# A change to a kernel

A Trainium2 kernel in raw Bass. Each change is traced through the code before it is run; then its result is given, and at the end why.

## The inputs

From the reference program:

~~~python
kernel_name = 'mk_gnn_ffn_d4_gnn_r16_c83fb4'
~~~

The reference program's inputs, by name, type and shape:

~~~text
x: float32 [3125, 256]
src: int32 [50000]
dst: int32 [50000]
edge_attr_256: float32 [50000, 256]
L0_gnn_W: float32 [256, 256]
L0_gnn_b: float32 [256]
L0_ffn_Wr: float32 [256, 8]
L0_ffn_W1s: float32 [256, 1024]
L0_ffn_b1s: float32 [1024]
L0_ffn_W2s: float32 [1024, 256]
L0_ffn_b2s: float32 [256]
L0_ffn_W1p: float32 [8, 256, 1024]
L0_ffn_b1p: float32 [8, 1024]
L0_ffn_W2p: float32 [8, 1024, 256]
L0_ffn_b2p: float32 [8, 256]
L1_gnn_W1: float32 [256, 512]
L1_gnn_b1: float32 [512]
L1_gnn_bn_gamma: float32 [512]
L1_gnn_bn_beta: float32 [512]
L1_gnn_W2: float32 [512, 256]
L1_gnn_b2: float32 [256]
L1_gnn_ln_w: float32 [256]
L1_gnn_ln_b: float32 [256]
L1_gnn_gn_w: float32 [256]
L1_gnn_gn_b: float32 [256]
L1_gnn_gn_ms: float32 [256]
L1_ffn_router_w: float32 [32, 256]
L1_ffn_router_b: float32 [32]
L1_ffn_W1: float32 [32, 256, 64]
L1_ffn_b1: float32 [32, 64]
L1_ffn_W2: float32 [32, 64, 256]
L1_ffn_b2: float32 [32, 256]
L2_gnn_W_s: float32 [256, 256]
L2_gnn_W_t: float32 [256, 256]
L2_gnn_W_attn: float32 [1, 256]
L2_gnn_W_fc: float32 [256, 256]
L2_gnn_b_fc: float32 [256]
L2_ffn_gate_w: float32 [256, 16]
L2_ffn_gate_b: float32 [16]
L2_ffn_w1: float32 [16, 256, 512]
L2_ffn_b1: float32 [16, 512]
L2_ffn_w2: float32 [16, 512, 256]
L2_ffn_b2: float32 [16, 256]
L2_ffn_gamma: float32 [256]
L2_ffn_beta: float32 [256]
L3_gnn_W: float32 [256, 256]
L3_gnn_attn_l: float32 [4, 64]
L3_gnn_attn_r: float32 [4, 64]
L3_ffn_W_fx: float32 [256, 512]
L3_ffn_b_fx: float32 [512]
L3_ffn_W_x: float32 [256, 512]
L3_ffn_b_x: float32 [512]
L3_ffn_W_slice: float32 [64, 64]
L3_ffn_b_slice: float32 [64]
L3_ffn_W_q: float32 [64, 64]
L3_ffn_W_k: float32 [64, 64]
L3_ffn_W_v: float32 [64, 64]
L3_ffn_W_out: float32 [512, 256]
L3_ffn_b_out: float32 [256]
L3_ffn_temperature: float32 [1, 8, 1, 1]
~~~

## The kernel

This version passes the check below. Parts that the changes do not touch are left out, as marked.

~~~python
from contextlib import ExitStack
import numpy as np
import concourse.bass as bass
import concourse.mybir as mybir
F32 = mybir.dt.float32
I32 = mybir.dt.int32
U32 = mybir.dt.uint32
BF16 = mybir.dt.bfloat16
F16 = mybir.dt.float16
ALU = mybir.AluOpType
ACT = mybir.ActivationFunctionType
AXX = mybir.AxisListType.X
ENG = mybir.EngineType
N = 3125
D = 256
T = 25
PT = 125
# ... lines 18 to 27 left out
    def n(self, count):
        assert 0 < count <= self.total, (count, self.total)
        return self.sem, self.base + count * self.step
# ... lines 31 to 43 left out
    def n(self, k):
        return self.marks[k % len(self.marks)].n(k // len(self.marks) + 1)
# ... lines 46 to 55 left out
class Kit:
    def __init__(self, nc, ctx, a, out):
# ... lines 58 to 62 left out
        self.bank = [ctx.enter_context(nc.psum_tensor(f"bank{i}", [128, 512], F32)) for i in range(8)]
        self.met = self.semaphore("met")
        self.own_v = Own(self.semaphore("own_v"))
# ... lines 66 to 71 left out
        self.ident = self.cst[:, 0:128]
        self.tri = self.cst[:, 128:256]
        self.ones = self.cst[:, 256:384]
        self.iota = self.cst[:, 384:512]
# ... lines 76 to 78 left out
        self.X = sb("X", [PT, T * D])
# ... lines 80 to 95 left out
        self.mv = sb("mv", [128, T * 2])
        self.sd = sb("sd", [128, T])
        self.rs = sb("rs", [128, T])
# ... lines 99 to 125 left out
    def g(self, cols, dt=F32):
        o = self.g_at
        self.g_at += cols
        assert self.g_at <= self.g_size, self.g_at
        x = self.small[:, o:o + cols]
        return x if dt is F32 else x.bitcast(dt)
    def mark(self, total, step=1, keep=False, kind="sig"):
        spare = self.spare[kind]
        phys = spare.pop(0) if spare and not keep else [self.semaphore(kind), 0]
        m = Mark(phys[0], phys[1], total, step)
        phys[1] += total * step
        if not keep:
            self.open.append((kind, phys))
        self.every.append(m)
        return m
# ... lines 141 to 160 left out
    def xt(self, t):
        return self.X[:, t * D:(t + 1) * D]
    def values(self, etype, ap, hi):
        _, vals = self.nc.values_load_multi_w_load_instructions(
            ap, engines=(etype,), min_val=0, max_val=hi,
            skip_runtime_bounds_check_because="tile numbers are sums of comparisons, bounded by the shapes")
# ... lines 167 to 175 left out
    def __init__(self, K, etype, table, hi, length=EP):
        self.K, self.etype, self.table, self.hi, self.length = K, etype, table, hi, length
# ... lines 178 to 181 left out
def ln_tile(K, v, t, src, last=None):
    v.bn_stats(K.st[0:PT, 6 * t:6 * t + 6], src).then_inc(*K.own_v.up)
    v.wait_ge(*K.own_v.all)
    v.bn_aggr(K.mv[0:PT, 2 * t:2 * t + 2], K.st[0:PT, 6 * t:6 * t + 6]).then_inc(*(last or K.own_v).up)
class LnStats:
    def __init__(self, K, fresh=False):
        self.K = K
        self.var, self.root = (K.mark(1) if fresh else None), K.mark(1)
    def scalar(self, a):
        K = self.K
# ... lines 192 to 194 left out
        a.activation(K.sd[0:PT, :], var, ACT.Sqrt, bias=K.epsT[0:PT, 0:1]).then_inc(*self.root.up)
    def vector(self, v):
        K = self.K
        v.wait_ge(*self.root.n(1))
        v.reciprocal(K.rs[0:PT, :], K.sd[0:PT, :]).then_inc(*K.own_v.up)
        v.wait_ge(*K.own_v.all)
def ln_apply(K, v, t, o, src=None):
    return v.tensor_scalar(o, K.xt(t) if src is None else src, K.mv[0:PT, 2 * t:2 * t + 1], K.rs[0:PT, t:t + 1],
                           ALU.subtract, ALU.mult)
class Group:
    def __init__(self, K, n, C, TP, wt, al, slot, row):
        self.K, self.n, self.C, self.TP, self.wt, self.slot, self.row = K, n, C, TP, wt, slot, row
# ... lines 207 to 213 left out
    def vector(self, v, val):
        K, n, C, TP, own = self.K, self.n, self.C, self.TP, self.K.own_v
# ... lines 216 to 221 left out
        v.tensor_tensor(ohv, val.unsqueeze(1).broadcast_to([PT, n, C]), K.iota[0:PT, 0:n].unsqueeze(2).broadcast_to([PT, n, C]),
                        ALU.is_equal).then_inc(*own.up)
# ... lines 224 to 253 left out
        v.tensor_tensor(scv, scv, off[0:PT, 0:n].unsqueeze(2).broadcast_to([PT, n, C]), ALU.add).then_inc(*own.up)
# ... lines 255 to 274 left out
        if n * TP <= n * C:
            ge = sc[:, 0:n * TP].rearrange("p (k i) -> p k i", i=n)
            v.wait_ge(*own.all)
            v.tensor_tensor(ge, K.iotaT[:, 0:TP].unsqueeze(2).broadcast_to([128, TP, n]),
                            tbe[:, 0:n].unsqueeze(1).broadcast_to([128, TP, n]), ALU.is_ge).then_inc(*own.up)
# ... lines 280 to 290 left out
        K, n, b = self.K, self.n, self.K.bank[7]
# ... lines 292 to 296 left out
        self.K, self.oh, self.sc, self.x = K, oh, sc, x
# ... lines 298 to 307 left out
        own = self.K.own_v
# ... lines 309 to 338 left out
        own, b = self.K.own_v, self.K.bank[7]
# ... lines 340 to 362 left out
        own = self.K.own_v
# ... lines 364 to 377 left out
        K = self.K
# ... lines 379 to 381 left out
class Sort:
# ... lines 383 to 385 left out
        self.K = K
# ... lines 387 to 417 left out
        K, a = self.K, self.K.a
# ... lines 419 to 430 left out
        K = self.K
# ... lines 432 to 441 left out
    def vector(self, v, edges):
        K, own, r = self.K, self.K.own_v, self.rank
# ... lines 444 to 474 left out
        for c in range(EC):
            if c >= 6:
                v.wait_ge(*self.deg.n(c - 5))
            v.tensor_scalar(self.ohl[c % 6][:, 0:PT], self.iota16[:, 0:PT], r.lf[:, c:c + 1], None, ALU.is_equal).then_inc(*self.oneh.up)
# ... lines 479 to 497 left out
        for e in range(self.NP):
# ... lines 499 to 503 left out
            v.tensor_scalar(self.pl[e % 4][1], self.iota16[:, 0:128], r.pf[:, c:c + 1], self.hi[:, c:c + 1],
                            ALU.is_equal, ALU.mult).then_inc(*self.place.up)
            if e == 12:
                edges.vector(v)
            if e % 10 == 5:
                t = e // 10
                if t < T:
                    if t >= 2:
                        v.wait_ge(*self.flipped.n(t - 1))
                    ln_apply(K, v, t, self.xn[t % 2][0:PT, :]).then_inc(*self.normed.up)
# ... lines 514 to 530 left out
    def tensor(self, p):
        K = self.K
# ... lines 533 to 539 left out
        for e in range(self.NP):
# ... lines 541 to 544 left out
            if e % 10 == 7 and e // 10 < T:
# ... lines 546 to 550 left out
                p.transpose(K.bank[2 + t % 2][:, 128:128 + PT], self.xn[t % 2][0:PT, 128:256], K.ident[0:PT, 0:PT]).then_inc(*self.flipped.up)
# ... lines 552 to 559 left out
    def scalar(self, a):
        K = self.K
# ... lines 562 to 565 left out
        a.activation(self.degs[0:PT, 0:T], K.bank[6][0:PT, 0:T], ACT.Sqrt, bias=K.ones[0:PT, 0:1]).then_inc(*self.root_d.up)
        a.wait_ge(*self.ready.n(1))
        for i in range(T + 1):
# ... lines 569 to 573 left out
            if i >= 1:
                t = i - 1
                a.wait_ge(*self.product.n(t + 1))
                a.activation(self.acc[0:PT, t * D:(t + 1) * D], K.bank[4 + t % 2][0:PT, 0:D], ACT.Copy, scale=K.dis[0:PT, t:t + 1]).then_inc(*self.stored.up)
    def gpsimd(self, g):
        K = self.K
# ... lines 580 to 592 left out
        self.K, self.sort = K, sort
# ... lines 594 to 598 left out
        K = self.K
# ... lines 600 to 603 left out
        K, own, r = self.K, self.K.own_v, self.rank
# ... lines 605 to 651 left out
        self.K, self.sort = K, sort
# ... lines 653 to 655 left out
        K = self.K
# ... lines 657 to 668 left out
class EdgeRows:
# ... lines 670 to 672 left out
        self.K, self.sort = K, sort
# ... lines 674 to 684 left out
        K, own, r = self.K, self.K.own_v, self.sort.rank
# ... lines 686 to 706 left out
    def sync_last(self, s):
        s.wait_ge(*self.cleared.n(1))
        s.dma_start(self.K.eaS[128 * EC:128 * NTE, :].rearrange("(k p) d -> p k d", p=128),
                    self.zero.unsqueeze(1).broadcast_to([128, NTE - EC, D])).then_inc(*self.last.up)
    def blanks(self, g):
        K = self.K
# ... lines 713 to 720 left out
        K = self.K
# ... lines 722 to 727 left out
        K = self.K
# ... lines 729 to 741 left out
class Project:
    def __init__(self, K, n_stores, fresh=False):
        self.K = K
# ... lines 745 to 749 left out
    def normalize(self, v, t):
        if t >= 2:
            v.wait_ge(*self.flipped.n(t - 1))
        ln_apply(self.K, v, t, self.xn[t % 2][0:PT, :]).then_inc(*self.normed.up)
    def transpose(self, p, t):
        K = self.K
        p.wait_ge(*self.normed.n(t + 1))
        if t >= 2:
            p.wait_ge(*self.turned.n(t - 1))
        p.transpose(K.bank[t % 2][:, 0:PT], self.xn[t % 2][0:PT, 0:128], K.ident[0:PT, 0:PT])
        p.transpose(K.bank[t % 2][:, 128:128 + PT], self.xn[t % 2][0:PT, 128:256], K.ident[0:PT, 0:PT]).then_inc(*self.flipped.up)
# ... lines 761 to 775 left out
class EdgeSum:
    RG, RO, LAG = 8, 4, 3
    def __init__(self, K, acc, edge_rows=None, beside=None):
        self.K, self.acc, self.edge_rows, self.beside = K, acc, edge_rows, beside
# ... lines 780 to 788 left out
        K = self.K
# ... lines 790 to 801 left out
    def vector(self, v):
        K, acc = self.K, self.acc
        at = Offsets(K, ENG.DVE, K.wiD, 24 * 256)
        for i in range(1, NTE + self.LAG):
            if i <= NTE:
# ... lines 807 to 809 left out
                v.tensor_scalar(self.oh[k % self.RO][:, 0:PT], K.iota[:, 0:PT], K.locD[:, k:k + 1], None, ALU.is_equal).then_inc(*self.oneh.up)
# ... lines 811 to 843 left out
class L0Out:
    def __init__(self, K, acc, t_b):
        self.K, self.acc, self.t_b = K, acc, t_b
    def vector(self, v):
        K, own = self.K, self.K.own_v
        v.wait_ge(*self.t_b)
        for t in range(T):
# ... lines 851 to 853 left out
            v.scalar_tensor_tensor(out=K.xt(t), in0=at, scalar=0.0, in1=K.xt(t), op0=ALU.max, op1=ALU.add).then_inc(*own.up)
            v.wait_ge(*own.all)
            ln_tile(K, v, t, K.xt(t))
class Moe:
    def __init__(self, K, layer, E, top, F, NT, key, router, rbias, ecols, shared=False, post=None, side=None):
        self.K, self.layer, self.E, self.top, self.F, self.NT, self.ecols, self.shared = K, layer, E, top, F, NT, ecols, shared
        self.key, self.router, self.rbias, self.post, self.side = key, router, rbias, post, side
        g = K.g
        self.hc, self.nch, self.w2off, self.C = min(128, F), (F + 127) // 128, 2 * F, T * top
        C = self.C
        K.w_at, K.g_at = 0, 0
        self.w2 = self.nch * D
        self.RW, self.LH, self.LS, self.RT = (6, 2, 4, 3) if self.nch == 1 else (3, 1, 3, 3)
        self.w2s = K.W(E * self.w2)
# ... lines 868 to 871 left out
        self.n_w = (E + self.step - 1) // self.step
        self.every = max(1, (T - 1) // self.n_w)
        self.rw, self.rb, self.b1, self.b2 = g(2 * E), g(E), g(E * self.nch), g(D)
        self.t_rw, self.t_rb, self.t_b1, self.t_b2 = K.ticket(), K.ticket(), K.ticket(), K.ticket()
        if shared:
            self.b1s = g(8)
            self.t_ws, self.t_b1s, self.t_wb = K.ticket(), K.ticket(), K.ticket()
        self.weights = K.dma(self.n_w, keep=True)
        self.ch, self.wA, self.wB = g(C), g(T), g(T)
        self.wt = g(64)
# ... lines 882 to 887 stand in the diff
        self.xT = [g(256) for _ in range(2)]
        self.lg = g(T * E)
        self.HALF = 13
        if shared:
            self.hsh = [g(8 * 128) for _ in range(2)]
            self.ysh = g(D)
# ... lines 894 to 899 left out
        K.g_at = kept[1]
        self.group = Group(K, E, C, 64, self.wt, g, self.si[0:PT, :], self.ri[0:PT, :])
# ... lines 902 to 905 left out
        if top == 2:
            self.gap, self.ratio = K.mark(1), K.mark(1)
        K.close()
        K.g_at = kept[1]
# ... lines 910 to 919 left out
        self.e_flip, self.e_turn, self.e_bias = K.mark(NT), K.mark(NT), K.mark(NT)
        self.e_hid, self.e_act = ([K.mark(NT) for _ in range(self.nh)] for _ in range(2))
        self.e_y, self.e_yc = K.mark(NT), K.mark(NT)
        self.y_out = K.ring(self.RY2, NT)
        K.close()
# ... lines 925 to 937 stand in the diff
        if layer == 2:
# ... lines 939 to 944 stand in the diff
        load(s, self.t_rw, self.rw, a[self.router])
        load(s, self.t_rb, self.rb[0:PT, :], a[self.rbias])
        if self.shared:
            load(s, self.t_ws, self.ws, a["L0_ws"])
            load(s, self.t_b1s, self.b1s, a["L0_b1s"])
            load(s, self.t_wb, K.wb[:, :], a["L0_b2s"])
        load(s, self.t_b1, self.b1[0:self.hc, :], a[self.key + "b1"])
        load(s, self.t_b2, self.b2[0:E, :], a[self.key + "b2"])
        for t in range(T):
            s.wait_ge(*self.normed.n(t + 1))
            i = t // self.every
            if t % self.every == min(1, self.every - 1) and i < self.n_w:
                lo, hi = i * self.step, min((i + 1) * self.step, E)
# ... lines 958 to 965 left out
    def scores_vector(self, v):
        K, E = self.K, self.E
# ... lines 968 to 970 left out
        for i in range(T + 3):
            if i < T:
# ... lines 973 to 975 left out
                ln_apply(K, v, i, self.xn[i % 4][0:PT, :]).then_inc(*self.normed.up)
            if i >= 3 and self.shared:
# ... lines 978 to 982 left out
                v.tensor_tensor(K.xt(t), K.xt(t), self.ysh[0:PT, :], ALU.add).then_inc(*K.own_v.up)
# ... lines 984 to 986 left out
    def choose(self, v, lo, hi):
        K, E, own = self.K, self.E, self.K.own_v
        n = hi - lo
        lg = self.lg[0:PT, lo * E:hi * E].rearrange("p (t e) -> p t e", e=E)
# ... lines 991 to 993 left out
        v.tensor_tensor(lg, K.bank[6 + (lo > 0)][0:PT, 0:n * E].rearrange("p (t e) -> p t e", e=E),
                        self.rb[0:PT, :].unsqueeze(1).broadcast_to([PT, n, E]), ALU.add).then_inc(*own.up)
        v.wait_ge(*own.all)
        for t in range(lo, hi):
            v.max(out=self.m8[0:PT, 8 * t:8 * t + 8], in_=self.lg[0:PT, t * E:(t + 1) * E]).then_inc(*own.up)
        v.wait_ge(*own.all)
        for t in range(lo, hi):
            v.max_index(out=self.i8[0:PT, 8 * t:8 * t + 8], in_max=self.m8[0:PT, 8 * t:8 * t + 8],
                        in_values=self.lg[0:PT, t * E:(t + 1) * E]).then_inc(*own.up)
        v.wait_ge(*own.all)
    def scores_flip(self, p, t):
        K = self.K
# ... lines 1006 to 1008 left out
        p.transpose(K.bank[t % 2][:, 0:PT], self.xn[t % 4][0:PT, 0:128], K.ident[0:PT, 0:PT])
        p.transpose(K.bank[t % 2][:, 128:128 + PT], self.xn[t % 4][0:PT, 128:256], K.ident[0:PT, 0:PT]).then_inc(*self.flipped.up)
    def scores_tensor(self, p):
        K, E, F = self.K, self.E, self.F
# ... lines 1013 to 1016 left out
        for t in range(T + 1):
            if t < T:
# ... lines 1019 to 1030 left out
                at = t % self.HALF * E
# ... lines 1032 to 1047 left out
        K = self.K
# ... lines 1049 to 1065 left out
    def scores_gelu(self, a, t, hf):
# ... lines 1067 to 1069 left out
        for j in range(4):
            f = 4 * hf + j
            ins = a.activation(self.hsh[t % 2][:, f * 128:f * 128 + PT], self.K.bank[3 + hf][:, j * 128:j * 128 + PT], ACT.Gelu, bias=self.b1s[:, f:f + 1])
        ins.then_inc(*self.gelu[hf].up)
    def group_vector(self, v):
        K, own, top, E = self.K, self.K.own_v, self.top, self.E
        m83 = self.m8[0:PT, :].rearrange("p (t c) -> p t c", c=8)
        i83 = self.i8[0:PT, :].rearrange("p (t c) -> p t c", c=8)
        wA, wB, tmpf = self.wA[0:PT, :], self.wB[0:PT, :], self.tmpf
        v.tensor_copy(self.ch[0:PT, :].rearrange("p (t k) -> p t k", k=top), i83[:, :, 0:top]).then_inc(*own.up)
        if top == 2:
            v.tensor_tensor(wA, m83[:, :, 1], m83[:, :, 0], ALU.subtract).then_inc(*self.gap.up)
        v.tensor_copy(self.iota16, K.iota).then_inc(*own.up)
        v.memset(self.si, 0).then_inc(*own.up)
        if top == 2:
            v.wait_ge(*self.ratio.n(1))
            v.tensor_scalar(wA, wB, 1.0, None, ALU.add).then_inc(*own.up)
            v.wait_ge(*own.all)
            v.reciprocal(wA, wA).then_inc(*own.up)
            v.wait_ge(*own.all)
            v.tensor_tensor(wB, wB, wA, ALU.mult).then_inc(*own.up)
        self.group.vector(v, self.ch[0:PT, :])
        pf, kf = self.group.pf, self.group.kf
        for c in range(self.C):
# ... lines 1094 to 1096 left out
            v.tensor_scalar(self.ohp[c % 4][0:PT, :], self.iota16[0:PT, :], pf[0:PT, c:c + 1], None, ALU.is_equal)
            v.tensor_scalar(ohk[0:PT, 0:64], self.iota16[0:PT, 0:64], kf[0:PT, c:c + 1], float(c // top), ALU.is_equal, ALU.mult)
            v.tensor_scalar(ohk[0:PT, 64:128], self.iota16[0:PT, 0:64], kf[0:PT, c:c + 1], K.tokf[:, 0:1],
                            ALU.is_equal, ALU.mult).then_inc(*self.placed.up)
# ... lines 1101 to 1115 left out
    def group_scalar(self, a):
        if self.top == 2:
            a.wait_ge(*self.gap.n(1))
            a.activation(self.wB[0:PT, :], self.wA[0:PT, :], ACT.Exp).then_inc(*self.ratio.up)
# ... lines 1120 to 1126 left out
        K = self.K
# ... lines 1128 to 1137 left out
    def expert_vector(self, v):
        K, NT, nh, hc, nch = self.K, self.NT, self.nh, self.hc, self.nch
        at = Offsets(K, ENG.DVE, self.wi2, (self.E - 1) * nch, 64)
        v.wait_ge(*self.t_b1)
        for i in range(NT + self.LS):
            if i < NT:
                off = at.at(i)
# ... lines 1145 to 1156 stand in the diff
        K, NT, nh, nch, hc, F = self.K, self.NT, self.nh, self.nch, self.hc, self.F
        at = Offsets(K, ENG.PE, self.wiB, (self.E - 1) * self.w2, 64)
        p.wait_ge(*self.weights.all)
        for i in range(NT + self.LS):
            if i < NT:
                p.wait_ge(*self.rows_in.n(i))
                if i >= 2:
                    p.wait_ge(*self.e_turn.n(i - 1))
                p.transpose(K.bank[i % 2][:, 0:128], self.xg[i % self.RX][:, 0:128], K.ident)
                p.transpose(K.bank[i % 2][:, 128:256], self.xg[i % self.RX][:, 128:256], K.ident).then_inc(*self.e_flip.up)
# ... lines 1167 to 1195 left out
    def expert_scalar(self, a):
        K, NT, nh, hc = self.K, self.NT, self.nh, self.hc
        at = Offsets(K, ENG.Activation, self.wi1, (self.E - 1) * self.ecols, 64)
        for k in range(self.RW):
            self.expert_weights(a, at, k)
        for i in range(NT + self.LS + 1):
# ... lines 1202 to 1206 left out
            if self.LH <= i < NT + self.LH:
# ... lines 1208 to 1211 left out
                for hf in range(nh):
                    a.wait_ge(*self.e_hid[hf].n(k + 1))
                    for j in range(self.nb):
                        f = 4 * hf + j
                        ins = a.activation(self.hT[k % self.RT][0:hc, f * 128:(f + 1) * 128], self.hidden(k, hf)[0:hc, j * 128:j * 128 + 128],
                                           ACT.Gelu if self.layer == 0 else ACT.Relu, bias=self.bsel[k % self.RB][0:hc, f:f + 1])
# ... lines 1218 to 1220 left out
            if i > self.LS:
                k = i - self.LS - 1
                a.wait_ge(*self.e_yc.n(k + 1))
                a.dma_start(K.ytabs[self.layer][k * 128:(k + 1) * 128, :], self.ysb[k % self.RY2]).then_inc(*self.y_out.up(k))
        for k in range(NT - self.RY2, NT):
            a.wait_ge(*self.y_out.n(k))
    def combine_gpsimd(self, g):
        K = self.K
        for c in range(self.C):
            if c >= self.RY:
# ... lines 1231 to 1239 stand in the diff
                bias = K.bank[2 + t % 2][0:PT, 0:D]
                v.wait_ge(*self.c_bias.n(t + 1))
                v.wait_ge(*self.y_in.n(top * t))
                if top == 2:
                    v.scalar_tensor_tensor(out=tp, in0=self.yr[(2 * t) % self.RY][0:PT, :], scalar=self.wA[0:PT, t:t + 1], in1=bias,
                                           op0=ALU.mult, op1=ALU.add).then_inc(*self.c_row.up)
                    v.wait_ge(*self.c_row.n(2 * t + 1))
                    v.wait_ge(*self.y_in.n(2 * t + 1))
                    v.scalar_tensor_tensor(out=tp, in0=self.yr[(2 * t + 1) % self.RY][0:PT, :], scalar=self.wB[0:PT, t:t + 1], in1=tp,
                                           op0=ALU.mult, op1=ALU.add).then_inc(*self.c_row.up)
                else:
                    v.tensor_tensor(tp, self.yr[t % self.RY][0:PT, :], bias, ALU.add).then_inc(*self.c_row.up)
                v.wait_ge(*self.c_row.n(top * (t + 1)))
# ... lines 1253 to 1298 stand in the diff
        for t in range(5 * q, 5 * q + 5):
            v.bn_stats(K.st[0:PT, 6 * t:6 * t + 6], K.xt(t)).then_inc(*own.up)
        v.wait_ge(*own.all)
        for t in range(5 * q, 5 * q + 5):
            v.bn_aggr(K.mv[0:PT, 2 * t:2 * t + 2], K.st[0:PT, 6 * t:6 * t + 6]).then_inc(*own.up)
    def table_sync(self, s):
        K = self.K
        for t in range(T):
            s.wait_ge(*self.c_norm.n(t + 1))
            s.dma_start(K.tabA[t * PT:(t + 1) * PT, :], self.table[0:PT, t * D:(t + 1) * D]).then_inc(*self.c_out.up(t))
# ... lines 1309 to 1311 left out
    def combine_tensor(self, p):
        K, E = self.K, self.E
        p.wait_ge(*self.t_b2)
        for i in range(T + 1):
            if i >= 1:
                t = i - 1
                p.wait_ge(*self.c_turn.n(t + 1))
                if t >= 2:
# ... lines 1320 to 1329 stand in the diff
            a.wait_ge(*self.c_flip.n(t + 1))
# ... lines 1331 to 1340 stand in the diff
        a.wait_ge(*self.c_var.n(q + 1))
        a.activation(K.sd[0:PT, 5 * q:5 * q + 5], var, ACT.Sqrt, bias=K.epsT[0:PT, 0:1]).then_inc(*self.c_root.up)
    def sync(self, s):
        self.scores_sync(s)
        self.K.meet(s, "s")
        if self.side:
# ... lines 1347 to 1350 left out
        if self.layer == 0:
            self.table_sync(s)
        if self.layer == 2:
            load(s, self.t_g, self.gam, self.K.a["L2f_gam"])
            load(s, self.t_be, self.bet, self.K.a["L2f_bet"])
        self.K.meet(s, "s")
    def gpsimd(self, g):
# ... lines 1358 to 1365 left out
        if self.layer == 0:
# ... lines 1367 to 1395 left out
def post_add(K, v, moe, t, tp):
    v.tensor_tensor(K.xt(t), K.xt(t), tp, ALU.add).then_inc(*K.own_v.up)
    v.wait_ge(*K.own_v.all)
    ln_tile(K, v, t, K.xt(t), moe.c_var if t % 5 == 4 else None)
def post_relu(K, v, moe, t, tp):
    v.scalar_tensor_tensor(out=K.xt(t), in0=tp, scalar=0.0, in1=K.xt(t), op0=ALU.max, op1=ALU.add).then_inc(*K.own_v.up)
    v.wait_ge(*K.own_v.all)
# ... lines 1403 to 1410 stand in the diff
class SideWork:
    def __init__(self, edges, edge_count, source, source_count):
        self.edges, self.edge_count, self.source, self.source_count = edges, edge_count, source, source_count
    def gpsimd(self, g, i):
        if self.edges:
# ... lines 1416 to 1422 left out
        K.w_at = K.g_at = 0
        self.acc, self.h1, self.h2 = K.W(T * D), K.W(4 * N), K.W(2 * N)
class L1Mlp:
    CHUNKS = [(i * 500, min(500, N - i * 500)) for i in range(7)]
    def __init__(self, K, tab, source):
        self.K, self.tab, self.source = K, tab, source
        g = K.g
        K.g_at = 0
# ... lines 1431 to 1445 left out
        self.back, self.out = K.mark(T), K.mark(T)
# ... lines 1447 to 1451 left out
    def gpsimd(self, g):
# ... lines 1453 to 1459 left out
        for t in range(T):
            g.wait_ge(*self.back.n(t + 1))
            self.source.gpsimd(g, 1)
    def tensor(self, p):
        K, acc = self.K, self.tab.acc
        p.wait_ge(*self.t_w1)
        for t in range(T):
            if t >= 2:
                p.wait_ge(*self.turned.n(t - 1))
            p.transpose(K.bank[t % 2][:, 0:PT], acc[0:PT, t * D:t * D + 128], K.ident[0:PT, 0:PT])
            p.transpose(K.bank[t % 2][:, 128:128 + PT], acc[0:PT, t * D + 128:t * D + 256], K.ident[0:PT, 0:PT]).then_inc(*self.flipped.up)
# ... lines 1471 to 1493 left out
        for t in range(T):
            if t >= 2:
                p.wait_ge(*self.out.n(t - 1))
            for o in range(2):
                m = p.transpose(K.bank[t % 2][0:PT, o * 128:(o + 1) * 128], self.h2v[:, o, t * PT:(t + 1) * PT], K.ident)
            m.then_inc(*self.back.up)
    def scalar(self, a):
        K = self.K
# ... lines 1502 to 1513 left out
        a.activation(self.b4[:, 0:4], bv[:, :, 1], ACT.Sqrt, bias=K.epsT[:, 0:1]).then_inc(*self.root1.up)
# ... lines 1515 to 1519 left out
        for i, o in enumerate((self.q[6][:, 1:2], self.q[0])):
            a.wait_ge(*self.var2.n(i + 1))
            a.activation(o, o, ACT.Sqrt, bias=K.epsT[:, 0:1]).then_inc(*self.root2.up)
# ... lines 1523 to 1526 left out
    def vector(self, v):
        K, own = self.K, self.K.own_v
# ... lines 1529 to 1593 left out
        for t in range(T):
            tp = self.tmp[t % 2][0:PT, :]
            ln_apply(K, v, t, tp).then_inc(*own.up)
            v.wait_ge(*own.all)
            v.tensor_tensor(K.xt(t), K.xt(t), tp, ALU.add).then_inc(*own.up)
            v.wait_ge(*own.all)
            v.wait_ge(*self.back.n(t + 1))
            v.tensor_tensor(K.xt(t), K.xt(t), K.bank[t % 2][0:PT, 0:D], ALU.add).then_inc(*self.out.up)
# ... lines 1602 to 1617 left out
        K.w_at = K.g_at = 0
# ... lines 1619 to 1643 left out
        K, a = self.K, self.K.a
# ... lines 1645 to 1656 left out
        K, own = self.K, self.K.own_v
# ... lines 1658 to 1732 left out
class LocRows:
    NB, P = 4, 104
    def __init__(self, K, al, pieces):
        self.K, self.pieces, self.n = K, pieces, len(pieces)
# ... lines 1737 to 1739 left out
        K = self.K
# ... lines 1741 to 1745 left out
        K, w = self.K, 128 * self.n
# ... lines 1747 to 1749 left out
    def sync(self, s):
        rows = self.row[0:self.P, :].rearrange("p (b c e) -> p b c e", b=self.NB, c=self.n)
        s.wait_ge(*self.turned.all)
        for c, (loc, table) in enumerate(self.pieces):
            s.dma_start(table.rearrange("(b p) e -> p b e", p=self.P), rows[:, :, c, :]).then_inc(*self.kept.up)
        s.wait_ge(*self.kept.all)
class Flipped:
    G = 8
    def __init__(self, K, table, al):
        self.K, self.table = K, table
# ... lines 1760 to 1763 left out
    def sync(self, s, g):
# ... lines 1765 to 1767 left out
        s.dma_start(self.row[g % 2], row.unsqueeze(0).broadcast_to([128, self.G * 128])).then_inc(*self.row_in.up(g))
    def vector(self, v, g):
        v.wait_ge(*self.row_in.n(g))
        v.tensor_scalar(self.ohT[g % 2], self.row[g % 2], self.K.lane[:, 0:1], None, ALU.is_equal).then_inc(*self.made.up)
# ... lines 1772 to 1775 left out
class L2Max:
    LF = 4
    def __init__(self, K, proj):
        self.K, self.pr = K, proj
        g = K.g
        K.w_at, K.g_at = proj.w_end, 0
# ... lines 1782 to 1794 left out
        K, ps = self.K, self.pr.ps
# ... lines 1796 to 1805 left out
        K = self.K
# ... lines 1807 to 1810 left out
    def vector(self, v):
        K, pr, LF, flip = self.K, self.pr, self.LF, self.flip
        flip.vector(v, 0)
        flip.vector(v, 1)
        for k in range(NTE + LF):
            if k < NTE:
# ... lines 1817 to 1819 left out
                v.tensor_scalar(self.no[k % 5], K.iota, K.locS[:, k:k + 1], 1.0, ALU.is_equal, ALU.subtract).then_inc(*self.hole.up)
# ... lines 1821 to 1825 left out
            if k >= LF:
                j = k - LF
                v.wait_ge(*self.field.n(j + 1))
                v.tensor_reduce(pr.TM[0:PT, j:j + 1], K.bank[4 + j % 4][0:PT, 0:128], AXX, ALU.max).then_inc(*self.top.up)
# ... lines 1830 to 1832 left out
            if k >= LF:
                j = k - LF
                v.wait_ge(*self.top.n(j + 1))
# ... lines 1836 to 1838 left out
    def scalar(self, a):
        K, pr, LF = self.K, self.pr, self.LF
        self.locs.scalar(a)
        for k in range(NTE + LF):
            if k < NTE:
# ... lines 1844 to 1846 left out
                a.activation(self.dg[k % 5], K.ident, ACT.Copy, scale=pr.Ecol[:, k:k + 1]).then_inc(*self.spread.up)
# ... lines 1848 to 1855 left out
        K, pr, LF, flip = self.K, self.pr, self.LF, self.flip
# ... lines 1857 to 1876 left out
class L2Combine:
    def __init__(self, K, proj):
        self.K, self.pr = K, proj
        g = K.g
        K.w_at, K.g_at = proj.w_end, 0
# ... lines 1882 to 1885 left out
        self.scale, self.shift = g(32), g(32)
# ... lines 1887 to 1893 left out
    def vector(self, v):
        K, pr, own = self.K, self.pr, self.K.own_v
        for i in range(T + 4):
# ... lines 1897 to 1910 left out
            if 4 <= i:
                t = i - 4
                v.wait_ge(*own.all)
                v.tensor_tensor(self.scale[0:PT, t:t + 1], pr.rden[0:PT, t:t + 1], K.rs[0:PT, t:t + 1], ALU.mult).then_inc(*own.up)
# ... lines 1915 to 1930 left out
    def scalar(self, a):
        K, pr = self.K, self.pr
        for i in range(T + 4):
            if i < T:
# ... lines 1935 to 1937 left out
                a.activation(self.ex[i % 3][0:PT, 0:NTE], self.pen[i % 4][0:PT, 0:NTE], ACT.Exp, bias=pr.nMw[0:PT, i:i + 1]).then_inc(*self.expo.up)
            if 4 <= i:
# ... lines 1940 to 1946 left out
                a.activation(row[:, 0:D], K.xt(t), ACT.Identity, scale=self.scale[0:PT, t:t + 1], bias=self.shift[0:PT, t:t + 1]).then_inc(*self.filled.up)
# ... lines 1948 to 1953 left out
class L2Sum:
    RB, LS, RO = 12, 4, 5
    def __init__(self, K, proj):
        self.K, self.pr = K, proj
        g = K.g
        K.w_at, K.g_at = proj.w_end, 0
# ... lines 1960 to 1973 left out
        K = self.K
# ... lines 1975 to 1978 left out
    def vector(self, v):
        K, pr, LS, flip = self.K, self.pr, self.LS, self.flip
# ... lines 1981 to 1983 left out
        for k in range(NTE + LS):
            if k < NTE:
                if k >= self.RO:
                    v.wait_ge(*self.weighted.n(k - self.RO + 1))
                v.tensor_scalar(self.oh[k % self.RO][:, 0:PT], K.iota[:, 0:PT], K.locD[:, k:k + 1], None, ALU.is_equal).then_inc(*self.oneh.up)
# ... lines 1989 to 2010 left out
    def scalar(self, a):
        K = self.K
        for k in range(NTE):
            s = self.sc[k % 4]
            a.wait_ge(*self.score.n(k + 1))
            a.activation(s[:, 2:3], s[:, 1:2], ACT.Exp, bias=self.gb[k % self.RB][:, DP + D:DP + D + 1]).then_inc(*self.expo.up)
# ... lines 2017 to 2020 left out
            a.activation(self.oh2[k % self.RO][:, 0:PT], self.oh[k % self.RO][:, 0:PT], ACT.Copy, scale=s[:, 2:3]).then_inc(*self.weighted.up)
    def tensor(self, p):
        K, pr, LS, flip = self.K, self.pr, self.LS, self.flip
# ... lines 2024 to 2038 left out
class L2Out:
    def __init__(self, K, proj):
        self.K, self.pr = K, proj
        K.w_at, K.g_at = proj.w_end, 0
# ... lines 2043 to 2050 left out
    def vector(self, v):
        K, own = self.K, self.K.own_v
        v.wait_ge(*self.t_b)
        for t in range(T):
            v.tensor_tensor(K.xt(t), K.xt(t), K.wb[0:PT, :], ALU.add).then_inc(*own.up)
            v.wait_ge(*own.all)
            v.wait_ge(*self.product.n(t + 1))
            v.tensor_tensor(K.xt(t), K.xt(t), K.bank[2 + t % 2][0:PT, 0:D], ALU.add).then_inc(*self.out.up)
# ... lines 2059 to 2061 left out
    def tensor(self, p):
        K, acc = self.K, self.pr.acc
        p.wait_ge(*self.t_f)
        for t in range(T):
# ... lines 2066 to 2068 left out
            p.transpose(K.bank[t % 2][:, 128:128 + PT], acc[0:PT, t * D + 128:t * D + 256], K.ident[0:PT, 0:PT]).then_inc(*self.flipped.up)
# ... lines 2070 to 2083 left out
class L3Project(Project):
    def __init__(self, K):
        W, g = K.W, K.g
        K.w_at = K.g_at = 0
# ... lines 2088 to 2105 left out
        K, a = self.K, self.K.a
# ... lines 2107 to 2114 left out
    def vector(self, v):
        K, own = self.K, self.K.own_v
# ... lines 2117 to 2119 left out
        for w, scale in ((self.wi8, 24.0), (self.wiA, float(AW)), (self.wi4, 4.0)):
            v.wait_ge(*own.all)
            v.tensor_scalar(self.tf, K.wtD[:, :], scale, None, ALU.mult).then_inc(*own.up)
# ... lines 2123 to 2133 left out
        K = self.K
# ... lines 2135 to 2144 left out
        K = self.K
# ... lines 2146 to 2162 left out
class L3Max:
    RG = 8
    def __init__(self, K, proj):
        self.K, self.pr = K, proj
        g = K.g
        K.w_at, K.g_at = proj.w_end, 0
# ... lines 2169 to 2172 left out
        self.oneh, self.spread, self.field, self.top, self.kept = (K.mark(NTE) for _ in range(5))
    def gpsimd(self, g):
        K = self.K
# ... lines 2176 to 2181 left out
        K = self.K
# ... lines 2183 to 2187 left out
    def vector(self, v):
        K, pr = self.K, self.pr
        at = Offsets(K, ENG.DVE, pr.wi4, 24 * 4)
        for i in range(3, NTE + 7):
            if i < NTE + 3:
# ... lines 2193 to 2196 left out
                v.tensor_scalar(self.no[k % 4][:, 0:PT], K.iota[:, 0:PT], K.locD[:, k:k + 1], 1.0, ALU.is_equal, ALU.subtract).then_inc(*self.oneh.up)
            if 6 <= i < NTE + 6:
# ... lines 2199 to 2202 left out
                v.tensor_reduce(self.tm[k % 4][0:PT, 0:4], K.bank[k % 4][0:PT, :].rearrange("p (h e) -> p h e", h=4), AXX, ALU.max).then_inc(*self.top.up)
            if i >= 7:
                k = i - 7
                best = pr.M3[0:PT, bass.ds(at.at(k), 4)]
                v.wait_ge(*self.top.n(k + 1))
# ... lines 2208 to 2211 left out
        K, pr = self.K, self.pr
# ... lines 2213 to 2221 left out
        K, pr = self.K, self.pr
# ... lines 2223 to 2232 left out
        self.K, self.pr = K, proj
        K.w_at, K.g_at = proj.w_end, 0
        self.t1 = K.g(T * 4)
    def vector(self, v):
        pr, own = self.pr, self.K.own_v
# ... lines 2238 to 2254 left out
        self.K, self.pr = K, proj
        g = K.g
        K.w_at, K.g_at = proj.w_end, 0
# ... lines 2258 to 2267 left out
        K = self.K
# ... lines 2269 to 2279 left out
        K, pr, own, GB = self.K, self.pr, self.K.own_v, self.GB
# ... lines 2281 to 2320 left out
        K, pr, GB = self.K, self.pr, self.GB
# ... lines 2322 to 2339 left out
        K, pr, GB = self.K, self.pr, self.GB
# ... lines 2341 to 2365 left out
        self.K, self.pr = K, proj
        K.w_at, K.g_at = proj.w_end, 0
# ... lines 2368 to 2371 left out
        K, own = self.K, self.K.own_v
# ... lines 2373 to 2402 left out
        self.K = K
        W, g = K.W, K.g
        K.w_at = K.g_at = 0
# ... lines 2406 to 2421 left out
        K.w_at, K.g_at = keep, 0
# ... lines 2423 to 2428 left out
        self.back, self.back_c = K.mark(8), K.mark(8)
        K.close()
        K.g_at = 0
# ... lines 2432 to 2435 left out
        K, a = self.K, self.K.a
# ... lines 2437 to 2452 left out
        K = self.K
# ... lines 2454 to 2540 left out
        K = self.K
# ... lines 2542 to 2563 left out
        K, own = self.K, self.K.own_v
# ... lines 2565 to 2667 left out
def build(nc, a, out):
    ctx = ExitStack()
    with ctx:
        K = Kit(nc, ctx, a, out)
# ... lines 2672 to 2674 left out
        K.w_at, K.g_at = sort.at, 0
# ... lines 2676 to 2699 left out
        m2 = Moe(K, 2, 16, 2, 512, 64, "L2f_", "L2f_wr", "L2f_br", 2048, post=post_norm)
# ... lines 2701 to 2950 left out
~~~

## The check

Each version is built for the chip and then run in the instruction-level simulator with its race detector on. The run must end, and the outputs must be finite and agree with the reference within bounds. A version can fail by a data race, a semaphore race, a deadlock, NaN or inf, wrong values, a read of memory that it has not written, or a refusal by the build. The simulator fills memory that was never written with NaN and refuses most reads of bytes that still belong to an earlier tile.

## Change 1, to the kernel above

~~~diff
--- before.py
+++ after.py
@@ -882,6 +882,7 @@
         self.wi1, self.wi2, self.wiB, self.tix = g(64, I32), g(64, I32), g(64, I32), g(64, I32)
         self.si, self.ri = g(C, I32), g(C, I32)
         self.m8, self.i8 = g(T * 8), g(T * 8, U32)
+        self.mk, self.mk2 = g(T * E), g(max(E, 8))
         kept = K.w_at, K.g_at
         self.stats = LnStats(K)
         self.xn = [g(D) for _ in range(4)]
@@ -925,13 +926,13 @@
         K.w_at, K.g_at = (0 if top == 2 else kept[0]), kept[1]
         self.RY = 4 * top
         self.yr = [g(D) for _ in range(self.RY)]
-        self.mk, self.mk2 = [g(max(E, 8)) for _ in range(2)], [g(max(E, 8)) for _ in range(2)]
         self.mkT, self.tmp = [g(128) for _ in range(2)], [g(D) for _ in range(2)]
         self.y_in = K.ring(8, C, "gather")
-        self.c_mask, self.c_flip, self.c_turn, self.c_bias = (K.mark(T) for _ in range(4))
+        self.c_flip, self.c_turn, self.c_bias = (K.mark(T) for _ in range(3))
+        self.shift, self.back = g(T), g(T)
         self.c_row = K.mark(C)
         if self.layer in (0, 2):
-            self.c_var, self.c_root = K.mark(T // 5), K.mark(T // 5)
+            self.c_var, self.c_root, self.c_shift = (K.mark(T // 5) for _ in range(3))
         if layer == 0:
             self.table = K.W(T * D)
             self.c_norm, self.c_out = K.mark(T), K.ring(4, T)
@@ -939,6 +940,7 @@
             self.ycol = K.W(T * D)
             self.gam, self.bet = K.W(D), K.W(D)
             self.t_g, self.t_be = K.ticket(), K.ticket()
+            self.c_first, self.c_base, self.c_moved, self.c_norm = K.mark(1), K.mark(T), K.mark(T // 5), K.mark(T)
         K.close()
     def scores_sync(self, s):
         K, a, E = self.K, self.K.a, self.E
@@ -1145,12 +1147,27 @@
                 if i >= self.RB:
                     v.wait_ge(*self.e_act[nh - 1].n(i - self.RB + 1))
                 v.tensor_copy(self.bsel[i % self.RB][0:hc, 0:nch], self.b1[0:hc, bass.ds(off, nch)]).then_inc(*self.e_bias.up)
+            if 2 <= i < T + 2:
+                self.mask(v, i - 2)
             if i >= self.LS:
                 k = i - self.LS
                 if k >= self.RY2:
                     v.wait_ge(*self.y_out.n(k - self.RY2))
                 v.wait_ge(*self.e_y.n(k + 1))
                 v.tensor_copy(self.ysb[k % self.RY2], K.bank[6 + k % 2][:, 0:D]).then_inc(*self.e_yc.up)
+    def mask(self, v, t):
+        K, own, E = self.K, self.K.own_v, self.E
+        m, m2 = self.mk[0:PT, t * E:(t + 1) * E], self.mk2[0:PT, 0:E]
+        if self.top == 2:
+            v.tensor_scalar(m, K.iota[0:PT, 0:E], self.ch[0:PT, 2 * t:2 * t + 1], self.wA[0:PT, t:t + 1], ALU.is_equal, ALU.mult)
+            if t:
+                v.wait_ge(*own.all)
+            v.tensor_scalar(m2, K.iota[0:PT, 0:E], self.ch[0:PT, 2 * t + 1:2 * t + 2], self.wB[0:PT, t:t + 1],
+                            ALU.is_equal, ALU.mult).then_inc(*own.up)
+            v.wait_ge(*own.all)
+            v.tensor_tensor(m, m, m2, ALU.add).then_inc(*own.up)
+        else:
+            v.tensor_scalar(m, K.iota[0:PT, 0:E], self.ch[0:PT, t:t + 1], None, ALU.is_equal)
     def hidden(self, k, hf):
         return self.K.bank[2 + self.nh * (k % self.HB) + hf]
     def expert_tensor(self, p):
@@ -1231,9 +1248,23 @@
                 g.wait_ge(*self.c_row.n(c - self.RY + 1))
             g.indirect_dma_start(out=self.yr[c % self.RY], out_offset=None, in_=K.ytabs[self.layer],
                                  in_offset=row_index(self.si, c)).then_inc(*self.y_in.up(c))
+            if self.layer == 2 and c >= 10 and c % 10 == 9:
+                self.moved_rows(g, c // 10 - 1)
+        if self.layer == 2:
+            self.moved_rows(g, T // 5 - 1)
+    def moved_rows(self, g, q):
+        K = self.K
+        x5 = K.X[:, 5 * q * D:(5 * q + 5) * D].rearrange("p (t d) -> p t d", d=D)
+        if q == 0:
+            g.wait_ge(*self.t_be)
+        g.wait_ge(*self.c_base.n(5 * q + 5))
+        g.tensor_tensor(x5, x5, self.bet[0:PT, :].unsqueeze(1).broadcast_to([PT, 5, D]), ALU.add).then_inc(*self.c_moved.up)
     def combine_vector(self, v):
-        K, own, E, top = self.K, self.K.own_v, self.E, self.top
-        for i in range(T + 2):
+        K, own, top = self.K, self.K.own_v, self.top
+        if self.layer == 2:
+            v.scalar_tensor_tensor(out=self.shift[0:PT, :], in0=K.mv[0:PT, :].rearrange("p (t c) -> p t c", c=2)[:, :, 0], scalar=-1.0,
+                                   in1=K.rs[0:PT, :], op0=ALU.mult, op1=ALU.mult).then_inc(*self.c_first.up)
+        for i in range(2, T + 2):
             if i >= 2:
                 t = i - 2
                 tp = self.tmp[t % 2][0:PT, :]
@@ -1253,46 +1284,40 @@
                 self.post(K, v, self, t, tp)
                 if self.layer in (0, 2) and t % 5 == 1 and t > 5:
                     self.five_rows(v, t // 5 - 1)
-            if i < T:
-                m, m2 = self.mk[i % 2][0:PT, 0:E], self.mk2[i % 2][0:PT, 0:E]
-                if i >= 2:
-                    v.wait_ge(*self.c_flip.n(i - 1))
-                if top == 2:
-                    v.tensor_scalar(m, K.iota[0:PT, 0:E], self.ch[0:PT, 2 * i:2 * i + 1], self.wA[0:PT, i:i + 1], ALU.is_equal, ALU.mult)
-                    v.tensor_scalar(m2, K.iota[0:PT, 0:E], self.ch[0:PT, 2 * i + 1:2 * i + 2], self.wB[0:PT, i:i + 1],
-                                    ALU.is_equal, ALU.mult).then_inc(*own.up)
-                    v.wait_ge(*own.all)
-                    v.tensor_tensor(m, m, m2, ALU.add).then_inc(*self.c_mask.up)
-                else:
-                    v.tensor_scalar(m, K.iota[0:PT, 0:E], self.ch[0:PT, i:i + 1], None, ALU.is_equal).then_inc(*self.c_mask.up)
+                if self.layer == 2 and t % 5 == 4 and t > 5:
+                    self.gained_rows(v, t // 5 - 1)
         if self.layer in (0, 2):
             self.five_rows(v, T // 5 - 1)
+        if self.layer == 2:
+            self.gained_rows(v, T // 5 - 1)
         v.wait_ge(*own.all)
     def five_rows(self, v, q):
         K, own = self.K, self.K.own_v
         v.wait_ge(*self.c_root.n(q + 1))
         v.reciprocal(K.rs[0:PT, 5 * q:5 * q + 5], K.sd[0:PT, 5 * q:5 * q + 5]).then_inc(*own.up)
         v.wait_ge(*own.all)
-        if self.layer == 0:
-            for t in range(5 * q, 5 * q + 5):
-                ln_apply(K, v, t, self.table[0:PT, t * D:(t + 1) * D]).then_inc(*self.c_norm.up)
-        if self.layer == 2:
-            self.gained_rows(v, q)
+        q5 = slice(5 * q, 5 * q + 5)
+        v.scalar_tensor_tensor(out=self.back[0:PT, q5], in0=K.mv[0:PT, 10 * q:10 * q + 10].rearrange("p (t c) -> p t c", c=2)[:, :, 0], scalar=-1.0,
+                               in1=K.rs[0:PT, q5], op0=ALU.mult, op1=ALU.mult).then_inc(*self.c_shift.up)
+    def normal_rows(self, a, q):
+        K = self.K
+        a.wait_ge(*self.c_shift.n(q + 1))
+        for t in range(5 * q, 5 * q + 5):
+            if self.layer == 0:
+                o, x = self.table[0:PT, t * D:(t + 1) * D], K.xt(t)
+            else:
+                o = x = self.ycol[0:PT, t * D:(t + 1) * D]
+            a.activation(o, x, ACT.Identity, scale=K.rs[0:PT, t:t + 1], bias=self.back[0:PT, t:t + 1]).then_inc(*self.c_norm.up)
     def gained_rows(self, v, q):
         K, own = self.K, self.K.own_v
         y = self.ycol[0:PT, 5 * q * D:(5 * q + 5) * D]
         y3 = y.rearrange("p (t d) -> p t d", d=D)
         x5 = K.X[:, 5 * q * D:(5 * q + 5) * D]
-        for t in range(5 * q, 5 * q + 5):
-            yt = self.ycol[0:PT, t * D:(t + 1) * D]
-            ln_apply(K, v, t, yt, yt).then_inc(*own.up)
         if q == 0:
             v.wait_ge(*self.t_g)
-            v.wait_ge(*self.t_be)
-        v.wait_ge(*own.all)
+        v.wait_ge(*self.c_norm.n(5 * q + 5))
         v.tensor_tensor(y3, y3, self.gam[0:PT, :].unsqueeze(1).broadcast_to([PT, 5, D]), ALU.mult).then_inc(*own.up)
-        v.wait_ge(*own.all)
-        v.tensor_tensor(y3, y3, self.bet[0:PT, :].unsqueeze(1).broadcast_to([PT, 5, D]), ALU.add).then_inc(*own.up)
+        v.wait_ge(*self.c_moved.n(q + 1))
         v.wait_ge(*own.all)
         v.tensor_tensor(x5, x5, y, ALU.add).then_inc(*own.up)
         v.wait_ge(*own.all)
@@ -1320,10 +1345,9 @@
                     p.wait_ge(*self.c_row.n(self.top * (t - 1)))
                 p.matmul(K.bank[2 + t % 2][0:PT, 0:D], self.mkT[t % 2][0:E, 0:PT], self.b2[0:E, :], start=True, stop=True).then_inc(*self.c_bias.up)
             if i < T:
-                p.wait_ge(*self.c_mask.n(i + 1))
                 if i >= 2:
                     p.wait_ge(*self.c_turn.n(i - 1))
-                p.transpose(K.bank[i % 2][0:E, 0:PT], self.mk[i % 2][0:PT, 0:E], K.ident[0:PT, 0:PT]).then_inc(*self.c_flip.up)
+                p.transpose(K.bank[i % 2][0:E, 0:PT], self.mk[0:PT, i * E:(i + 1) * E], K.ident[0:PT, 0:PT]).then_inc(*self.c_flip.up)
     def combine_scalar(self, a):
         K, E = self.K, self.E
         for t in range(T):
@@ -1331,10 +1355,18 @@
             if t >= 2:
                 a.wait_ge(*self.c_bias.n(t - 1))
             a.activation(self.mkT[t % 2][0:E, 0:PT], K.bank[t % 2][0:E, 0:PT], ACT.Copy).then_inc(*self.c_turn.up)
+            if self.layer == 2:
+                if t == 0:
+                    a.wait_ge(*self.c_first.n(1))
+                a.activation(self.ycol[0:PT, t * D:(t + 1) * D], K.xt(t), ACT.Identity, scale=K.rs[0:PT, t:t + 1],
+                             bias=self.shift[0:PT, t:t + 1]).then_inc(*self.c_base.up)
             if self.layer in (0, 2) and t % 5 == 1 and t > 5:
                 self.five_roots(a, t // 5 - 1)
+            if self.layer in (0, 2) and t % 5 == 3 and t > 5:
+                self.normal_rows(a, t // 5 - 1)
         if self.layer in (0, 2):
             self.five_roots(a, T // 5 - 1)
+            self.normal_rows(a, T // 5 - 1)
     def five_roots(self, a, q):
         K = self.K
         var = K.mv[0:PT, 10 * q:10 * q + 10].rearrange("p (t c) -> p t c", c=2)[:, :, 1]
@@ -1403,8 +1435,7 @@
     ln_tile(K, v, t, K.xt(t))
 def post_norm(K, v, moe, t, tp):
     o = moe.ycol[0:PT, t * D:(t + 1) * D]
-    ln_apply(K, v, t, o).then_inc(*K.own_v.up)
-    v.wait_ge(*K.own_v.all)
+    v.wait_ge(*moe.c_base.n(t + 1))
     v.tensor_tensor(o, o, tp, ALU.add).then_inc(*K.own_v.up)
     v.wait_ge(*K.own_v.all)
     ln_tile(K, v, t, o, moe.c_var if t % 5 == 4 else None)
~~~

### Trace

1. Hunks in order.
- Before `kept`: `self.mk` becomes `g(T * E)` and `self.mk2` one `g(max(E, 8))`.
- Combine allocation: the old pairs and `c_mask` go. `shift`, `back`, `c_shift` (5) arrive, and for layer 2 `c_first` (1), `c_base` (25), `c_moved` (5), `c_norm` (25).
- `expert_vector` calls `mask(v, i - 2)`.
- `combine_gpsimd` gains `moved_rows`, adding `bet` to `X`.
- `combine_vector` starts with the `shift` computation and loops from 2. The mask code leaves it and `gained_rows` is called later.
- `five_rows` makes `back`. `normal_rows` on ScalarE applies the norm, and `gained_rows` drops norm and bet.
- `combine_tensor` reads `mk` by column range without a mask wait.
- `combine_scalar` writes `ycol` base rows. `post_norm` waits `c_base`.

2. Do the masks survive until combine? `mk`, `mk2`, `ch`, `wA`, `wB` are all taken before `kept = K.w_at, K.g_at`, and later layouts restart at `kept[1]`. No later layout of this Moe overlaps them. At E=16, `mk` is 400 columns per partition against 64 for the old four pieces. `g_size` and several layouts are left out, so the total cannot be formed; this remains a small risk.

3. Mask trips, top 2. At i=2, t=0: `m` gets columns 0:16, `m2` is written with an own increment, `wait_ge(*own.all)`, then the add. The first write carries no increment; is it covered? The following `m2` instruction on the strict FIFO VectorE queue carries one, and the add waits for it. At t=1 the added `if t: v.wait_ge(*own.all)` holds the overwrite of `m2` until the add of t=0 is complete. At t=24 (i=26) columns 384:400 are written. Layer 2 has NT=64 and LS of at least 3, so i reaches 26. For the other layers NT is in omitted calls; 25 tiles of 125 rows make at least 3125 assignments, hence at least 25 tiles of 128, and 25+3 trips still contain i=26. All masks get written.

4. Can PE read a mask too early, with `c_mask` gone? The last mask is followed on VectorE by `e_yc` copies. Those completions feed the PE's bank reuse in the experts, and the expert-to-combine meeting (its lines are omitted) separates the phases that share `kept[1]` memory. The printed sync side shows `K.meet(s, "s")`. For top 1 the mask has no increment, but later `e_yc` completions follow it on the in-order engine. The removed `c_flip` wait protected a two-slot `mk`; each t now has its own columns, so no overwrite remains. The PSUM bank turnover still has `p.wait_ge(*self.c_turn.n(i - 1))`.

5. `shift`: in0 is `mv[:, :, 0]`, [125,25] at stride 2, in1 is `rs` [125,25], out [125,25]. The result is -mean*rs, and ACT computes x*rs + shift, the same normalization. The operands are fp32 SBUF, and ScalarE takes per-partition pointer scale and bias as the Trainium skill's ScalarE page states. ACT waits `c_first.n(1)` first. Does a later `bn_aggr` overwrite `mv` while the first instruction reads it? VectorE waits `c_base.n(1)` in `post_norm` before any `ln_tile`, and that follows `c_first`. Ordered.

6. Does `five_rows(0)` overwrite `rs[0:5]` under ACT's base reads? It runs at t=6, after `c_base.n(7)` and `c_root.n(1)`. Closed. `back[0:5]` is computed after `wait_ge(*own.all)` on the reciprocal. The mean columns 0..3 were incremented through own, and column 4 through `c_var`, met by way of `c_root`. ACT waits `c_shift.n(1)` before reading `rs` and `back`.

7. `ycol` handovers for tile t: ACT base, `c_base`, VectorE `o += tp` with own and a wait, stats, `c_shift`, ACT in place, `c_norm`, then VectorE multiply after `c_norm.n(5q+5)`. Each cross-engine handover has a wait. Layer 0 writes `table` from ACT, and `table_sync` waits `c_norm.n(t + 1)`; 25 increments match. The layer 0 `K.xt(t)` read by ACT was finished before `c_var`.

8. `X` in layer 2. Readers are ACT base rows; the next writer is GpSimd after `c_base.n(5 * q + 5)`, then VectorE after `c_moved.n(q + 1)`. `post_norm` no longer reads X. The add takes [125,5,256] operands, all SBUF, so GpSimd may run it. `bet` is loaded under `t_be`, which g waits for at q=0. VectorE no longer reads `bet`, and `gam` keeps its `t_g` wait. Consecutive Pool instructions do not order the Q7 cores, but `moved_rows` works on separate tile columns per q and reads no earlier Pool result. The value is (x+bet)+norm*gam, differing only in rounding.

9. Counts in `combine_gpsimd`: c=19, 29, 39, 49 give q=0,1,2,3, and the tail gives 4, so 5 increments. VectorE: `five_rows` at t=6,11,16,21 then the tail; `gained_rows` at t=9,14,19,24 for q=0..3 then the tail. ACT: roots at t=6,11,16,21, normal rows at 8,13,18,23, then both for q=4.

10. Is there a cycle? First group:
- Gather 19 needs `c_row.n(12)`, VectorE t=5. `moved_rows(0)` then needs `c_base.n(5)`, ACT t=4.
- ACT t=6 roots need VectorE t=4, whose bias needs ACT t=4.
- ACT t=8 needs PE transpose 8. PE before it does bias 7, needing `c_row.n(12)`, VectorE t=5. Its normal rows need `c_shift.n(1)`, VectorE t=6, whose bias 6 needs ACT t=6.
- VectorE t=9 needs bias 9, ACT t=9, behind normal rows 0, already free. `gained_rows(0)` needs those rows and `moved_rows(0)`.

At q=3: `gained_rows(3)` at t=24 needs normal rows at ACT t=23 (VectorE t=21) and moved rows after gather 49, which needs `c_row.n(42)`, VectorE t=20. The tail roots need `c_var.n(5)` from VectorE t=24, incremented in `post_norm` before `gained_rows(3)`. Then come `five_rows(4)`, normal rows 4, `gained_rows(4)`, with `moved_rows(4)` needing `c_base.n(25)`. No cycle.

11. `mv` again: `gained_rows(q)` rewrites `mv` for the next LN. The `back` instruction that read it signals `c_shift`, ACT waited for that before `c_norm`, and VectorE waited `c_norm`. Ordered. The ACT variance read precedes `c_root`, also waited.

12. Marks recycled at `K.close()`: is each new one drained before reuse? `c_first` and `c_shift` by ACT, `c_base` by VectorE up to 25, `c_moved` by VectorE up to 5, `c_norm` by VectorE or by sync up to 25. Each counter has one incrementing engine. The total of hardware semaphores rests on omitted lines; only four more marks are open in layer 2.

13. Weighing. No fault follows from the printed lines. The riskiest new access is GpSimd's in-place write of `X` between ACT's base reads and VectorE's add, closed by `g.wait_ge(*self.c_base.n(5 * q + 5))` and `v.wait_ge(*self.c_moved.n(q + 1))`. What remains is the unseen size of the small region and the unseen meeting before the first mask transpose. The forecast is a pass.

Verdict before the run: it passes the check (chance of passing: 83 in 100).

### Result

The version passed the check. It also gave the right result on a Trainium2 chip.

## Why change 1 passed

A near version deadlocked:

~~~text
DeadlockException: Deadlock detected!
simulate(): machine quiescent with 13 timeline(s) still parked — deadlock:
  Core 0: PE is stuck at I-72902 (Matmult, kernel.py:1348): sig_45 (Sem144) is 16 and must be >= 18. ACT I-49775 (Activation, kernel.py:1548) would add 1, but comes 632 instructions after I-48652, where ACT is stuck; 675 more instructions would add to it.
  Core 0: SP is stuck at I-133023 (DMACopy, kernel.py:1335): sig_22 (Sem121) is 3 and must be >= 4. ACT I-48699 (Activation, kernel.py:1312) would add 1, but comes 32 instructions after I-48652, where ACT is stuck; 259 more instructions would add to it.
[cut]
~~~

From that version to this one:

~~~diff
--- before.py
+++ after.py
@@ -930,5 +930,5 @@
         self.y_in = K.ring(8, C, "gather")
         self.c_flip, self.c_turn, self.c_bias = (K.mark(T) for _ in range(3))
-        self.shift = g(T)
+        self.shift, self.back = g(T), g(T)
         self.c_row = K.mark(C)
         if self.layer in (0, 2):
@@ -1298,7 +1298,5 @@
         v.wait_ge(*own.all)
         q5 = slice(5 * q, 5 * q + 5)
-        if self.layer == 2 and q == 0:
-            v.wait_ge(*self.c_base.all)
-        v.scalar_tensor_tensor(out=self.shift[0:PT, q5], in0=K.mv[0:PT, 10 * q:10 * q + 10].rearrange("p (t c) -> p t c", c=2)[:, :, 0], scalar=-1.0,
+        v.scalar_tensor_tensor(out=self.back[0:PT, q5], in0=K.mv[0:PT, 10 * q:10 * q + 10].rearrange("p (t c) -> p t c", c=2)[:, :, 0], scalar=-1.0,
                                in1=K.rs[0:PT, q5], op0=ALU.mult, op1=ALU.mult).then_inc(*self.c_shift.up)
     def normal_rows(self, a, q):
@@ -1310,5 +1308,5 @@
             else:
                 o = x = self.ycol[0:PT, t * D:(t + 1) * D]
-            a.activation(o, x, ACT.Identity, scale=K.rs[0:PT, t:t + 1], bias=self.shift[0:PT, t:t + 1]).then_inc(*self.c_norm.up)
+            a.activation(o, x, ACT.Identity, scale=K.rs[0:PT, t:t + 1], bias=self.back[0:PT, t:t + 1]).then_inc(*self.c_norm.up)
     def gained_rows(self, v, q):
         K, own = self.K, self.K.own_v
@@ -1363,8 +1361,11 @@
                 a.activation(self.ycol[0:PT, t * D:(t + 1) * D], K.xt(t), ACT.Identity, scale=K.rs[0:PT, t:t + 1],
                              bias=self.shift[0:PT, t:t + 1]).then_inc(*self.c_base.up)
+            if self.layer in (0, 2) and t % 5 == 1 and t > 5:
+                self.five_roots(a, t // 5 - 1)
+            if self.layer in (0, 2) and t % 5 == 3 and t > 5:
+                self.normal_rows(a, t // 5 - 1)
         if self.layer in (0, 2):
-            for q in range(T // 5):
-                self.five_roots(a, q)
-                self.normal_rows(a, q)
+            self.five_roots(a, T // 5 - 1)
+            self.normal_rows(a, T // 5 - 1)
     def five_roots(self, a, q):
         K = self.K
~~~

The place most likely to break is the loop between ScalarE and VectorE. VectorE at t=6 calls `five_rows(0)`, which starts with `v.wait_ge(*self.c_root.n(q + 1))`. That root must be issued before ScalarE depends on VectorE's later rows. Here `five_roots(a, t // 5 - 1)` sits inside the ScalarE loop, at t=6 too, and `normal_rows` at t=8.

The near version issued every root after the loop. VectorE stopped at t=6, with rows 0 to 6 done. PE's bias matmul for t=9 waits `c_row.n(self.top * (t - 1))`, 8 rows. It never issued, transpose 10 stood behind it, and ScalarE at t=10 waited for `c_flip.n(11)`, so it never reached the roots.

The message fits. PE's semaphore is 16 against 18, a gap of 2, likely one row at top 2. SP's missing add is the `normal_rows` activation, 32 instructions behind the stuck ACT. Since `table_sync` is the SP consumer of `c_norm`, this was likely layer 0.

The near version's `c_base.all` wait in layer 2 would close the same loop (not run separately). The separate `back` buffer lets that wait go without overwriting `shift`. The rule, that a wait must not need work queued behind what it holds up, comes from the code and the message.

The trace in hindsight. The forecast was right. Step 10 decided it, with step 9's trip counts: roots at ScalarE t=6 follow VectorE t=4, and VectorE t=6 needs only ScalarE t=6. Its numbers recount: gather 19 needs `c_row.n(12)`, gather 49 needs `c_row.n(42)`. It walked layer 2; the near version's message points to layer 0, where the same root and row waits apply. Steps 5, 6 and 11 close the reuse of `shift`, `rs` and `mv`. Step 2's space, step 4's meeting before the first mask transpose, and step 12's semaphore total rested on left-out lines; the pass settles that space and semaphores suffice, and that the race detector found nothing there. The chip run gave the right result.

To carry over. When work moves to another engine's loop, check that the instruction feeding a mid-loop wait is issued before the trip at which that engine itself needs the waiting engine's later rows, and that a shared scratch does not force a wait for the whole loop.
